# A change to a kernel

A Trainium2 kernel in Tile. Each change is traced through the code before it is run; then its result is given, and at the end why.

## The inputs

From the reference program:

~~~python
kernel_name = 'mk_sandwich_d2_jaxref_r8_d8c273'
~~~

The reference program's inputs, by name, type and shape:

~~~text
L0_attn_x: float32 [4, 1024, 128]
L0_attn_time_decay: float32 [128]
L0_attn_time_first: float32 [128]
L0_attn_time_shift: float32 [1, 1, 128]
L0_attn_Wk: float32 [128, 128]
L0_attn_Wv: float32 [128, 128]
L0_attn_Wr: float32 [128, 128]
L0_attn_Wck: float32 [512, 128]
L0_attn_Wcv: float32 [128, 512]
L0_attn_Wcr: float32 [128, 128]
L0_attn_ln1_w: float32 [128]
L0_attn_ln1_b: float32 [128]
L0_attn_ln2_w: float32 [128]
L0_attn_ln2_b: float32 [128]
L0_ffn_w_gate: float32 [16, 128]
L0_ffn_w1_e: float32 [16, 64, 128]
L0_ffn_w3_e: float32 [16, 64, 128]
L0_ffn_w2_e: float32 [16, 128, 64]
L0_ffn_w1_s: float32 [128, 128]
L0_ffn_w3_s: float32 [128, 128]
L0_ffn_w2_s: float32 [128, 128]
L1_attn_Wq: float32 [128, 128]
L1_attn_Wk: float32 [128, 128]
L1_attn_Wv: float32 [128, 128]
L1_attn_Wbeta: float32 [128, 32]
L1_attn_bbeta: float32 [32]
L1_attn_Wo: float32 [128, 128]
L1_attn_bo: float32 [128]
L1_attn_ln_gamma: float32 [128]
L1_attn_ln_beta: float32 [128]
L1_ffn_attn_norm_w: float32 [128]
L1_ffn_ffn_norm_w: float32 [128]
L1_ffn_wq: float32 [128, 128]
L1_ffn_wk: float32 [32, 128]
L1_ffn_wv: float32 [32, 128]
L1_ffn_wo: float32 [128, 128]
L1_ffn_gate_w: float32 [8, 128]
L1_ffn_expert_w: float32 [8, 128, 128]
~~~

## The kernel

This version passes the check below. Parts that the changes do not touch are left out, as marked.

~~~python
from collections import deque
from contextlib import ExitStack
import numpy as np
import concourse.bass as bass
import concourse.tile as tile
from concourse import mybir
from concourse.masks import make_causal_mask, make_identity
from concourse._compat import with_exitstack
FP = mybir.dt.float32
BF = mybir.dt.bfloat16
AF = mybir.ActivationFunctionType
ALU = mybir.AluOpType
AX = mybir.AxisListType
PSUM = bass.MemoryType.PSUM
P = 128
NB = 4
T = 1024
CH = 512
NH = T // CH
NBLK = T // P
# ... lines 21 to 25 left out
VI = {n: i for i, n in enumerate(VECS)}
def r3(ap, a):
    return ap.rearrange("p (a b) -> p a b", a=a)
@with_exitstack
def sandwich(ctx: ExitStack, tc: tile.TileContext, x, vecs, cmats, rope, wa, wb, wc, wd, out):
# ... lines 31 to 39 stand in the diff
    center, mean, selden = (cm[:, i * P : (i + 1) * P] for i in range(3))
    into = r3(cm[:, 3 * P :], 2)
# ... lines 42 to 46 left out
    xT = [const.tile([P, T], FP, name=f"xT{b}") for b in range(NB)]
    means = const.tile([P, NB, NBLK], FP, name="means")
# ... lines 49 to 57 left out
    wbt = pb.tile([P, 3 * 1024 + 3 * 128 + 16], FP, name="wbt")
# ... lines 59 to 68 left out
    eps5 = filled(1e-5, "eps5")
# ... lines 70 to 72 left out
    class Room:
        def __init__(self, pool, stage, bufs, sbuf=None, own=""):
            self.pool, self.stage, self.bufs, self.sbuf, self.own = pool, stage, bufs, sbuf, own
        def __call__(self, shape, name, dt=FP):
            return self.pool.tile(shape, dt, tag="mm" + self.stage, name=name, bufs=self.bufs)
        def scratch(self, tag, shape=(P, CH), bufs=2):
            return self.sbuf.tile(list(shape), FP, tag=tag + self.own, name=tag, bufs=bufs)
    def chunk(h):
        return slice(h * CH, (h + 1) * CH)
    def rstd(var, eps, scale=1.0, to=None):
        r = var if to is None else to
        nc.scalar.activation(r, var, AF.Ln, bias=eps, scale=scale)
        nc.scalar.activation(r, r, AF.Exp, scale=-0.5)
        return r
    def mean_square(pp, src, bias=0.0):
# ... lines 88 to 93 stand in the diff
        nc.scalar.activation(dst, dst, AF.Ln, bias=one)
        nc.scalar.activation(dst, dst, AF.Exp, scale=-1.0)
    def project(pp, lhsT, rhs, name):
        ps = pp([P, CH], name)
        nc.tensor.matmul(ps, lhsT=lhsT, rhs=rhs, start=True, stop=True)
        return ps
    def topk(vals, nb, n_e, k, restart, pool):
# ... lines 101 to 106 stand in the diff
        nc.vector.tensor_tensor(sel, vals, thr, op=ALU.is_gt)
# ... lines 108 to 113 stand in the diff
        flat = "p n e -> p (n e)"
        nc.vector.tensor_tensor_scan(
# ... lines 116 to 121 stand in the diff
        return sel
    def restarts(nb, n_e, pool, name):
# ... lines 124 to 127 left out
    def normalized(w, nb, n_e, plus, pool):
        s = pool.tile([P, nb, 1], FP, name="wsum")
        nc.vector.tensor_reduce(s, w, AX.X, ALU.add)
# ... lines 131 to 133 left out
        nc.vector.tensor_mul(w, w, s.to_broadcast([P, nb, n_e]))
    nfirst = const.tile([P, 1], FP, name="nfirst")
    nc.gpsimd.tensor_scalar_mul(nfirst, vec("time_first"), -1.0)
    def stage_a(b, pp):
# ... lines 138 to 141 left out
        x1 = buf("x1", (P, T))
        h2 = buf("h2", (P, T + 1))
# ... lines 144 to 152 left out
        def keep(t, which, h):
            if h + 1 < NH:
                nc.gpsimd.tensor_copy(carry[:, which : which + 1], t[:, CH : CH + 1])
        def sigmoid_steps(dst, src, plus=0.0):
            nc.vector.tensor_scalar(dst, src, plus, -41.0, ALU.add, ALU.max)
# ... lines 158 to 162 left out
        for h in range(NH):
# ... lines 164 to 172 left out
            pt = pp([P, CH], "x_t")
# ... lines 174 to 177 left out
            var = mean_square(pp, xT[b][:, c])
            yield
            rs = rstd(var, eps5, to=pp.scratch("rs"))
# ... lines 181 to 241 left out
            var = mean_square(pp, pc_)
            yield
            rs = rstd(var, eps5, to=pp.scratch("rs"))
# ... lines 245 to 250 left out
        for h in range(NH):
# ... lines 252 to 261 left out
            for j in range(4):
                kc = pa.tile([P, CH], FP, tag="kc", name="kc", bufs=4)
                nc.scalar.activation(kc, project(pp, wat[:, 3 + j, :], xx2, "kc_ps"), AF.Relu)
                nc.scalar.activation(kc, kc, AF.Square)
                kcs.append(kc)
# ... lines 267 to 270 left out
            yield from later_r
# ... lines 272 to 274 left out
            pc_ = project(pp, center, rc, "ln_c")
            var = mean_square(pp, pc_)
            yield
            rs = rstd(var, eps5, to=pp.scratch("rs"))
            yield
            nc.vector.tensor_mul(rc, pc_, rs)
            nc.gpsimd.tensor_add(xT[b][:, c], xT[b][:, c], rc)
            yield
    tri = pb.tile([P, 4, 4], FP, name="tri")
# ... lines 284 to 286 left out
    restart16 = restarts(NBLK, 16, pb, "restart16")
    w1 = r3(wbt[:, 0:1024], 8)
    w3 = r3(wbt[:, 1024:2048], 8)
    w2 = r3(wbt[:, 2048:3072], 8)
    w1s, w3s, w2s = (wbt[:, 3072 + i * P : 3072 + (i + 1) * P] for i in range(3))
    wgate = wbt[:, 3456:3472]
    def centered(w3d, n, pool, name):
        m = pool.tile([P, n, 1], FP, name=name, bufs=1)
        nc.vector.tensor_reduce(m, w3d, AX.X, ALU.add)
        nc.vector.tensor_scalar_mul(m, m, 1.0 / P)
        nc.gpsimd.tensor_sub(w3d, w3d, m.to_broadcast([P, n, P]))
    centered(w2, 8, pb, "w2mean")
    centered(w2s.unsqueeze(1), 1, pb, "w2smean")
    ready_b = {}
    def gates_b(b, pp):
# ... lines 302 to 311 stand in the diff
        for n in range(NBLK):
# ... lines 313 to 330 stand in the diff
        nc.vector.tensor_tensor(second, hi[:, :, 0], hi[:, :, 1], op=ALU.min)
        other = pb.tile([P, NBLK * 4], FP, name="other")
# ... lines 333 to 338 stand in the diff
        gt = pb.tile(shape, FP, name="gt")
        nc.vector.tensor_tensor(gt, theirs, mine, op=ALU.is_gt)
        ge = pb.tile(shape, FP, name="ge")
# ... lines 342 to 347 stand in the diff
        masked = pb.tile([P, NBLK, 16], FP, name="masked")
# ... lines 349 to 355 stand in the diff
        for h in range(NH):
# ... lines 357 to 404 stand in the diff
    wrot = const.tile([P, 2, P], FP, name="wrot", bufs=1)
    for i in range(2):
        src = wqk[i].rearrange("p (h a d) -> p h a d", a=2, d=4)
        dst = wrot[:, i, :].rearrange("p (h a d) -> p h a d", a=2, d=4)
        nc.gpsimd.tensor_copy(dst[:, :, 0, :], src[:, :, 1, :])
        nc.gpsimd.tensor_copy(dst[:, :, 1, :], src[:, :, 0, :])
    wbrep = const.tile([P, 2, P], FP, name="wbrep", bufs=1)
    for c in range(2):
        nc.gpsimd.tensor_copy(
            wbrep[:, c, :].rearrange("p (h d) -> p h d", d=8),
            wbeta[:, :, c : c + 1].to_broadcast([P, 16, 8]),
        )
    centered(wo_c.unsqueeze(1), 1, const, "womean")
# ... lines 418 to 420 left out
    with tc.tile_pool(name="pp0", bufs=1, space=PSUM) as pp0:
        for i, name in enumerate(("bo", "ln_beta")):
            ps = pp0.tile([P, 1], FP, name="less_ps", bufs=1)
            nc.tensor.matmul(ps, lhsT=center, rhs=vec(name), start=True, stop=True)
            nc.vector.tensor_copy(less[:, i : i + 1], ps)
    bo_c, beta_c = less[:, 0:1], less[:, 1:2]
    rope3 = rope.rearrange("p (a t) -> p a t", a=2)
    LAG = 8
# ... lines 429 to 442 stand in the diff
                return pc.tile([P, CH], FP, tag=f"st{i}", name=f"st{i}")
            tags = ["qs", "st0", "qs", "st1", "qs", "beta0", "qs", "st0", "qs", "st1", "beta1", "phi0"]
            tag = tags[own["n"] % len(tags)]
            own["n"] += 1
            return pc.tile([P, CH], FP, tag=tag, name=f"st{i}", bufs={"qs": 5, "st0": 2, "st1": 2}.get(tag, 1))
        behind_c = pc.tile([P, 2, 9], FP, tag="behind_c", name="behind_c")
        for h in range(NH):
            c = chunk(h)
            n2 = pc.tile([P, CH], FP, tag="n2", name="n2", bufs=1)
            if banks is None:
                phi = [pc.tile([P, CH], FP, tag=f"phi{i}", name=f"phi{i}", bufs=1) for i in range(2)]
                beta = [pc.tile([P, CH], FP, tag=f"beta{i}", name=f"beta{i}", bufs=1) for i in range(2)]
            else:
                phi = [
                    banks.tile([P, CH], FP, tag="q", name="q_phi"),
# ... lines 458 to 465 stand in the diff
            nc.vector.tensor_mul(n2, xT[b][:, c], rs)
            yield
            pv = project(pp, wv_c, n2, "v_ps")
            yield
            v = pc.tile([P, CH], FP, tag="o", name="v")
            nc.scalar.copy(v, pv)
            yield
            rows = dram.tile([P, CH], FP, tag="v", name="v_rows")
            nc.sync.dma_start(out=rows, in_=v)
            by_e = rows.rearrange("(h e) t -> e h t", e=8)
# ... lines 476 to 487 stand in the diff
                    pbt = beta[i]
                    nc.tensor.matmul(pbt, lhsT=wbrep[:, i, :], rhs=n2, start=True, stop=True)
                yield
                nc.gpsimd.tensor_add(u, u, w)
                nc.vector.tensor_scalar(beta[i], pbt, vec(f"bbeta{i}"), -41.0, ALU.add, ALU.max)
                yield
                nc.vector.tensor_scalar_min(w, u, 0.0)
                nc.scalar.activation(beta[i], beta[i], AF.Exp, scale=-1.0)
                nc.scalar.activation(beta[i], beta[i], AF.Ln, bias=one)
                yield
                nc.scalar.activation(w, w, AF.Exp)
                nc.scalar.activation(beta[i], beta[i], AF.Exp, scale=-1.0)
                yield
                nc.vector.scalar_tensor_tensor(phi[i], u, 0.0, w, op0=ALU.max, op1=ALU.add)
# ... lines 502 to 504 left out
            order = [8, 0, 1, 2, 3, 4, 5, 6, 7]
            values, kvs, sts, sums_e = {}, {8: k}, {}, {}
            def fetch(e):
                values[e] = pc.tile([P, CH], FP, tag="vrep", name="vrep", bufs=3)
                nc.sync.dma_start(out=values[e], in_=by_e[e].unsqueeze(1).to_broadcast([16, 8, CH]))
            def keyed(e):
                kvs[e] = pc.tile([P, CH], FP, tag="kv", name="kv")
                nc.gpsimd.tensor_mul(kvs[e], values.pop(e), k)
            def scan(e, i):
# ... lines 514 to 516 left out
                nc.vector.tensor_tensor_scan(
                    sts[e][i], beta[i], kvs[e], before if h else 0.0, op0=ALU.mult, op1=ALU.add,
                )
            def add(e):
                s0, s1 = sts.pop(e)
                if h + 1 < NH:
                    for i, st in enumerate((s0, s1)):
                        nc.scalar.copy(behind_c[:, i, e : e + 1], st[:, CH - 1 : CH])
                if banks is None:
                    sums_e[e] = [pc.tile([P, CH], FP, tag="qs", name="qs", bufs=5)]
                    nc.gpsimd.tensor_add(sums_e[e][0], s0, s1)
                else:
                    sums_e[e] = [s0, s1]
# ... lines 530 to 535 left out
            for n, e in enumerate(order + [None, None, None]):
# ... lines 537 to 545 left out
                if 1 <= n <= len(order):
                    add(order[n - 1])
                yield
                if 2 <= n <= len(order) + 1:
                    times_q(order[n - 2])
                yield
                if n == 3:
                    den = pp([P, CH], "den_ps")
                    parts = sums_e.pop(8)
                    for m, s_ in enumerate(parts):
                        nc.tensor.matmul(den, lhsT=selden, rhs=s_, start=(m == 0), stop=(m == len(parts) - 1))
                    yield
                    qz = pc.tile([P, CH], FP, tag="qz", name="qz", bufs=1)
                    nc.scalar.activation(qz, den, AF.Ln, bias=eps6)
                    nc.scalar.activation(qz, qz, AF.Exp, scale=-1.0)
                if n in ((7, 11) if banks is None else (6, 10)):
                    part = n // 8
                    pn = pp([P, CH], "num_ps")
                    four = [sums_e.pop(4 * part + e4) for e4 in range(4)]
                    for m in range(len(four[0])):
                        for e4 in range(4):
                            nc.tensor.matmul(
                                pn[32 * e4 : 32 * e4 + 32, :], lhsT=into[:, part, :], rhs=four[e4][m],
# ... lines 569 to 571 left out
                    o = pc.tile([P, CH], FP, tag="o", name="o")
                    nc.vector.tensor_mul(o, pn, qz)
                    os.append(o)
            yield
            po = pp([P, CH], "o_ps")
# ... lines 577 to 583 stand in the diff
            rs = rstd(var, eps5)
            yield
            nc.vector.tensor_mul(hh, hh, rs)
# ... lines 587 to 593 stand in the diff
            rs = rstd(var, eps5)
            yield
            nc.vector.tensor_mul(ho, ho, rs)
            yield
# ... lines 598 to 603 stand in the diff
    pp_c = ctx.enter_context(tc.tile_pool(name="pp1c", bufs=1, space=PSUM))
    banks_b, banks_a, banks_q = ExitStack(), ExitStack(), ExitStack()
    pp_b = banks_b.enter_context(tc.tile_pool(name="pp1b", bufs=1, space=PSUM))
    pp_a = banks_a.enter_context(tc.tile_pool(name="pp1a", bufs=1, space=PSUM))
    SIDE, BEHIND = 3, 12
    rooms_a = [Room(pp_a, "a", 3, pa, f"_{i}") for i in range(SIDE)]
    room_b = Room(pp_b, "b", 3, pb)
    running, waiting = [], list(range(NB))
    count = 0
    while running or waiting:
        if waiting and (len(running) == 0 or (len(running) < SIDE and count >= BEHIND)):
            b = waiting.pop(0)
            running.append(stage_a(b, rooms_a[b % SIDE]))
            count = 0
        running = [g for g in running if not next(g, True)]
        count += 1
    banks_a.close()
# ... lines 621 to 639 stand in the diff
    nc.gpsimd.tensor_copy(identb, ident)
    later = pk.tile([P, 4, P], BF, name="later")
# ... lines 642 to 644 left out
        nc.gpsimd.tensor_copy(later[:, k, :], m)
    wv_d, wo_d, wgate_d = wdt[:, 160:192], wdt[:, 192:320], wdt[:, 320:328]
# ... lines 647 to 659 stand in the diff
    moving = deque()
    now, due = [0], []
    def later_on(ticks, fn):
        due.append((now[0] + ticks, fn))
    def heads(b, h):
        c = chunk(h)
        if h == 0:
            vas[b] = pe.tile([P, NBLK, 4, 32], FP, tag="va", name="va")
# ... lines 668 to 674 stand in the diff
        n3 = n3s[b, h] = pe.tile([P, CH], FP, tag="n3", name="n3", bufs=4)
        a = pe.tile([P, CH], FP, tag="a", name="a", bufs=1)
        var = yield from mean_square_steps(room_f, xT[b][:, c])
        rs = rstd(var, eps5, to=room_f.scratch("rs"))
        both = rstd(var, eps11, scale=1.0 + 1e-6)
        yield
        nc.gpsimd.tensor_mul(n3, xT[b][:, c], rs)
# ... lines 682 to 701 stand in the diff
            nc.tensor.matmul(pv[:, j, :], lhsT=a[:, j * P : (j + 1) * P], rhs=wv_d, start=True, stop=True)
        yield
# ... lines 704 to 728 stand in the diff
        ms = pe.tile([P, 2, 16], FP, tag="ms", name="ms", bufs=3)
        def late(h0):
            sc = to_max([P, CH], "sm")
            view = r3(sc[:, : in_bank * n_s], in_bank)
# ... lines 733 to 739 stand in the diff
                view[:, :, n_s - P :], lhsT=identb, rhs=later[:, :in_bank, :], start=False, stop=True,
                skip_group_check=True,
            )
# ... lines 743 to 749 stand in the diff
            left = pe.tile([P, 16], FP, tag="ml", name="ml", bufs=3)
            top = ms[:, 0]
            if half:
# ... lines 753 to 757 left out
            def turned():
                pm = to_max([48, P], "m_ps", BF)
                nc.tensor.transpose(pm, mp.rearrange("p i h -> p (i h)"), identb)
                def kept():
                    mt = pe.tile([48, P], BF, tag="mt", name="mt", bufs=3)
                    nc.vector.tensor_copy(mt, pm)
                    def placed():
                        for k in range(3):
                            nc.sync.dma_start(
                                out=qr[KROWS + k : KROWS + k + 1, :, tb], in_=mt[16 * k : 16 * k + 16, :]
                            )
                    later_on(3, placed)
                later_on(1, kept)
            later_on(5, turned)
        units = [lambda h0=h0: late(h0) for h0 in range(0, 16, in_bank)]
        if half:
# ... lines 774 to 781 stand in the diff
                if (j, g) == (0, 0):
                    pavs[b, i] = pp([P, CH], "av")
                nc.tensor.matmul(
                    pavs[b, i][32 * g : 32 * g + 32, :], lhsT=va[:, j, g, :], rhs=pr, start=(j == 0), stop=(j == i),
                )
            if j == i:
                later_on(1, finish)
# ... lines 789 to 798 stand in the diff
                nc.gpsimd.affine_select(
                    out=every, in_=every, compare_op=ALU.is_ge, fill=0.0, base=0,
# ... lines 801 to 825 stand in the diff
        yield from wait_for_it()
        nc.scalar.activation(den, den, AF.Ln)
        nc.scalar.activation(den, den, AF.Exp, scale=-1.0)
        yield
        yield
        nc.gpsimd.tensor_mul(num, num, den)
# ... lines 832 to 838 stand in the diff
    def experts(b, h):
        yield from wait_for_it()
        yield from project_out(b, h)
# ... lines 842 to 860 stand in the diff
        yield
        nc.scalar.activation(lg, lg, AF.Exp)
        yield
        yield
        nc.vector.tensor_mul(sel, sel, lg)
        normalized(sel, 4, 8, 0.0, pd)
# ... lines 867 to 877 stand in the diff
        row = dram.tile([8, CH], FP, tag="row", name="row")
        nc.sync.dma_start(out=row, in_=comb)
# ... lines 880 to 912 stand in the diff
        yield
# ... lines 914 to 924 stand in the diff
        nc.sync.dma_start(
            out=out[b, h * CH : (h + 1) * CH, :].rearrange("(n p) c -> p n c", p=P), in_=last,
# ... lines 927 to 929 left out
    blocks = [(b, i) for b in range(NB) for i in range(NBLK)]
    def units_of(n):
        first = weighted(*blocks[n])
# ... lines 933 to 941 stand in the diff
            yield u
            while done < len(second) and (done + 1) * len(first) <= (k + 1) * len(second):
                yield second[done]
# ... lines 945 to 959 stand in the diff
            owed[0] = -1.0e9
    def tick():
        now[0] += 1
        while due and min(due, key=lambda d: d[0])[0] <= now[0]:
# ... lines 964 to 966 left out
        if moving and next(moving[0], True):
            moving.popleft()
        owed[0] += PER_TICK
# ... lines 970 to 1011 stand in the diff
        while held:
            held[0][0]()
            tick()
        while due or behind_it:
            tick()
def _constants():
# ... lines 1018 to 1026 left out
    freq = np.arange(T, dtype=np.float32)[:, None] * inv.astype(np.float32)[None, :]
    cos, sin = np.cos(freq).T, np.sin(freq).T
    rope = np.zeros((P, 2, T), np.float32)
# ... lines 1030 to 1033 left out
def _arrays(i):
# ... lines 1035 to 1045 left out
    def rows(w):
        return w.reshape(-1, P, w.shape[1]).transpose(1, 0, 2).reshape(P, -1)
    wa = [a[L0 + "Wk"].T, a[L0 + "Wv"].T, a[L0 + "Wr"].T, a[L0 + "Wck"].T, rows(a[L0 + "Wcv"].T), a[L0 + "Wcr"].T]
# ... lines 1049 to 1065 left out
def kernel(**inputs):
# ... lines 1067 to 1070 left out
    for name, a in _arrays(inputs).items():
        a = np.ascontiguousarray(a)
        arrays[f"in_{name}_dram"] = a
        args.append(nc.dram_tensor(f"in_{name}_dram", a.shape, mybir.dt.from_np(a.dtype), kind="ExternalInput").ap())
# ... lines 1075 to 1079 left out
~~~

## The check

Each version is built for the chip and then run in the instruction-level simulator with its race detector on. The run must end, and the outputs must be finite and agree with the reference within bounds. A version can fail by a data race, a semaphore race, a deadlock, NaN or inf, wrong values, a read of memory that it has not written, or a refusal by the build. The simulator fills memory that was never written with NaN and refuses most reads of bytes that still belong to an earlier tile. Tile gives a tile its slot at its first write; tiles of one tag take their slots in the order in which the code first writes them, while other ready work may be reordered; a deadlock over slots is found when the kernel is built.

## Change 1, to the kernel above

~~~diff
--- before.py
+++ after.py
@@ -31,9 +31,9 @@
     nc = tc.nc
     const = ctx.enter_context(tc.tile_pool(name="const", bufs=1))
     dram = ctx.enter_context(tc.tile_pool(name="dram", bufs=2, space=bass.MemoryType.DRAM))
-    for_a, for_b = ExitStack(), ExitStack()
+    for_a = ExitStack()
     pa = for_a.enter_context(tc.tile_pool(name="pa", bufs=1, side="left"))
-    pb = for_b.enter_context(tc.tile_pool(name="pb", bufs=1, side="right"))
+    pb = ctx.enter_context(tc.tile_pool(name="pb", bufs=1, side="right"))
     nc.scalar.preload_act_table_set("natural_log_exp_and_others")
     cm = const.tile([P, 3 * P + 64], FP, name="cm")
     nc.sync.dma_start(out=cm, in_=cmats)
@@ -88,6 +88,13 @@
         sq = pp.scratch("rs")
         nc.scalar.activation(sq, src, AF.Square, bias=bias)
         return project(pp, mean, sq, "ln_v")
+    def mean_square_steps(pp, src):
+        sq = pp.scratch("rs")
+        nc.scalar.activation(sq, src, AF.Square)
+        yield
+        ps = project(pp, mean, sq, "ln_v")
+        yield
+        return ps
     def sigmoid(dst, src, plus=0.0):
         nc.vector.tensor_scalar(dst, src, plus, -41.0, ALU.add, ALU.max)
         nc.scalar.activation(dst, dst, AF.Exp, scale=-1.0)
@@ -101,6 +108,7 @@
         v8 = pool.tile([P, nb, 8], FP, name="v8")
         for n in range(nb):
             nc.vector.max(out=v8[:, n, :], in_=vals[:, n, :])
+        yield
         shape = [P, nb, n_e]
         thr = v8[:, :, k - 1 : k].to_broadcast(shape)
         sel = pool.tile(shape, FP, name="sel")
@@ -108,6 +116,7 @@
         eq = pool.tile(shape, FP, name="eq")
         nc.vector.tensor_tensor(eq, vals, thr, op=ALU.is_equal)
         left = pool.tile([P, nb, 1], FP, name="left")
+        yield
         nc.vector.tensor_reduce(left, sel, AX.X, ALU.add)
         nc.vector.tensor_scalar(left, left, -1.0, float(k), ALU.mult, ALU.add)
         nth = pool.tile(shape, FP, name="nth")
@@ -116,6 +125,7 @@
             nth.rearrange(flat), restart.rearrange(flat), eq.rearrange(flat), 0.0,
             op0=ALU.mult, op1=ALU.add,
         )
+        yield
         nc.vector.tensor_tensor(nth, nth, left.to_broadcast(shape), op=ALU.is_le)
         nc.vector.tensor_mul(eq, eq, nth)
         nc.vector.tensor_add(sel, sel, eq)
@@ -302,10 +312,10 @@
         n1 = []
         ready_b[b] = n1, dram.tile([16, 8, T], FP, tag="rows", name="rows")
         for h in range(NH):
-            var = mean_square(pp, xT[b][:, chunk(h)])
-            yield
+            var = yield from mean_square_steps(pp, xT[b][:, chunk(h)])
             rs = rstd(var, eps5)
-            n1.append(pb.tile([P, CH], FP, tag="n1", name="n1", bufs=3))
+            yield
+            n1.append(pb.tile([P, CH], FP, tag="n1", name="n1", bufs=2))
             nc.vector.tensor_mul(n1[h], xT[b][:, chunk(h)], rs)
             yield
         pg = pp([P, NBLK, 16], "gate_ps")
@@ -313,18 +323,23 @@
             nc.tensor.matmul(
                 pg[:, n, :], lhsT=n1[n // 4][:, n % 4 * P : (n % 4 + 1) * P], rhs=wgate, start=True, stop=True
             )
-        yield
+            if n % 4 == 3:
+                yield
         s = pb.tile([P, NBLK, 16], FP, name="s")
         nc.vector.tensor_scalar_max(s, pg, -87.0)
+        yield
         nc.scalar.activation(s, s, AF.Exp, scale=-1.0)
+        yield
         nc.vector.tensor_scalar_add(s, s, 1.0)
         nc.vector.reciprocal(s, s)
+        yield
         pairs = s.rearrange("p n (a b) -> p (n a) b", b=2)
         hi = pb.tile([P, NBLK * 4, 2], FP, name="hi")
         lo = pb.tile([P, NBLK * 4, 2], FP, name="lo")
         flat = "p a b -> p (a b)"
         nc.vector.tensor_max(hi.rearrange(flat), pairs[:, :, 0], pairs[:, :, 1])
         nc.vector.tensor_tensor(lo.rearrange(flat), pairs[:, :, 0], pairs[:, :, 1], op=ALU.min)
+        yield
         best = pb.tile([P, NBLK * 4], FP, name="best")
         nc.vector.tensor_max(best, hi[:, :, 0], hi[:, :, 1])
         second = pb.tile([P, NBLK * 4], FP, name="second")
@@ -333,6 +348,7 @@
         nc.vector.tensor_max(other, lo[:, :, 0], lo[:, :, 1])
         nc.vector.tensor_max(second, second, other)
         nc.vector.tensor_add(best, best, second)
+        yield
         shape = [P, NBLK, 4, 4]
         mine = r3(best, NBLK).unsqueeze(3).to_broadcast(shape)
         theirs = r3(best, NBLK).unsqueeze(2).to_broadcast(shape)
@@ -342,6 +358,7 @@
         nc.vector.tensor_tensor(ge, theirs, mine, op=ALU.is_equal)
         nc.vector.tensor_mul(ge, ge, tri.unsqueeze(1).to_broadcast(shape))
         nc.vector.tensor_add(gt, gt, ge)
+        yield
         allowed = pb.tile([P, NBLK, 4], FP, name="allowed")
         nc.vector.tensor_reduce(allowed, gt, AX.X, ALU.add)
         nc.vector.tensor_single_scalar(allowed, allowed, 2.0, op=ALU.is_lt)
@@ -349,7 +366,8 @@
         m4 = masked.rearrange("p n (g e) -> p n g e", g=4)
         a4 = allowed.unsqueeze(3).to_broadcast(shape)
         nc.vector.tensor_mul(m4, s.rearrange("p n (g e) -> p n g e", g=4), a4)
-        sel = topk(masked, NBLK, 16, 4, restart16, pb)
+        sel = yield from topk(masked, NBLK, 16, 4, restart16, pb)
+        yield
         nc.vector.tensor_mul(sel, sel, s)
         normalized(sel, NBLK, 16, 1e-6, pb)
         yield
@@ -357,48 +375,60 @@
             pt = pp([16, CH], "comb_ps")
             for j in range(4):
                 nc.tensor.transpose(pt[:, j * P : (j + 1) * P], sel[:, h * 4 + j, :], ident)
-            comb = pb.tile([16, CH], FP, tag="comb", name="comb")
+            yield
+            comb = pb.tile([16, CH], FP, tag="gate", name="comb", bufs=3)
             nc.scalar.copy(comb, pt)
+            yield
             nc.sync.dma_start(
                 out=ready_b[b][1][:, :, chunk(h)], in_=comb.unsqueeze(1).to_broadcast([16, 8, CH])
             )
             yield
-    def stage_b(b, pp):
-        n1, rows = ready_b.pop(b)
-        pairs_of = rows.rearrange("(c e) k t -> c (e k) t", e=2)
-        for h in range(NH):
-            c = chunk(h)
-            py = pp([P, CH], "y_ps")
-            hid = []
-            def add_up(last):
-                w, a = hid.pop(0)
-                nc.tensor.matmul(py, lhsT=w, rhs=a, start=(w is w2s), stop=last)
-            for j in [8, 0, 1, 2, 3, 4, 5, 6, 7]:
-                shared = j == 8
-                pgate = project(pp, w1s if shared else w1[:, j, :], n1[h], "g_ps")
-                pup = project(pp, w3s if shared else w3[:, j, :], n1[h], "u_ps")
-                a = pb.tile([P, CH], FP, tag="hid", name="hid", bufs=4)
-                nc.vector.tensor_scalar_max(a, pgate, -41.0)
-                g = pb.tile([P, CH], FP, tag="g", name="g", bufs=2)
-                nc.scalar.activation(g, a, AF.Exp, scale=-1.0)
+    def gate_of(b, h, j):
+        gate = pb.tile([P, CH], FP, tag="gate", name="gate", bufs=3)
+        rows = ready_b[b][1].rearrange("(c e) k t -> c (e k) t", e=2)
+        nc.sync.dma_start(out=gate, in_=rows[j][:, chunk(h)].unsqueeze(1).to_broadcast([16, 8, CH]))
+        return gate
+    def stage_b(b, h, pp, bank_y):
+        n1, c = ready_b[b][0][h], chunk(h)
+        order = [8, 0, 1, 2, 3, 4, 5, 6, 7]
+        py = bank_y([P, CH], "y")
+        pgs, pups, acts, sigs = {}, {}, {}, {}
+        gates = {j: gate_of(b, h, j) for j in range(3)}
+        for n in range(len(order) + 3):
+            if n < len(order):
+                j = order[n]
+                pgs[n] = project(pp, w1s if j == 8 else w1[:, j, :], n1, "g_ps")
+            if n - 1 in acts:
+                g = sigs[n - 1] = pb.tile([P, CH], FP, tag="g", name="g", bufs=2)
+                nc.scalar.activation(g, acts[n - 1], AF.Exp, scale=-1.0)
                 nc.scalar.activation(g, g, AF.Ln, bias=one)
                 nc.scalar.activation(g, g, AF.Exp, scale=-1.0)
-                nc.vector.tensor_mul(a, pup, a)
-                if not shared:
-                    gate = pb.tile([P, CH], FP, tag="gate", name="gate", bufs=3)
-                    nc.sync.dma_start(out=gate, in_=pairs_of[j][:, c].unsqueeze(1).to_broadcast([16, 8, CH]))
-                    nc.gpsimd.tensor_mul(a, a, gate)
-                nc.vector.tensor_mul(a, a, g)
-                hid.append((w2s if shared else w2[:, j, :], a))
-                if len(hid) > 2:
-                    add_up(False)
-                yield
-            add_up(False)
-            add_up(True)
-            rs = rstd(mean_square(pp, py), eps5, to=pp.scratch("rs"))
-            nc.vector.tensor_mul(rs, py, rs)
-            nc.gpsimd.tensor_add(xT[b][:, c], xT[b][:, c], rs)
-            yield
+                nc.vector.tensor_mul(acts[n - 1], pups.pop(n - 1), acts[n - 1])
+            if n - 2 in sigs:
+                nc.vector.tensor_mul(acts[n - 2], acts[n - 2], sigs.pop(n - 2))
+            yield
+            if n < len(order):
+                acts[n] = pb.tile([P, CH], FP, tag="hid", name="hid", bufs=4)
+                nc.vector.tensor_scalar_max(acts[n], pgs.pop(n), -41.0)
+                pups[n] = project(pp, w3s if j == 8 else w3[:, j, :], n1, "u_ps")
+            if n >= 2 and n - 1 < len(order):
+                nc.gpsimd.tensor_mul(acts[n - 1], acts[n - 1], gates.pop(order[n - 1]))
+                if order[n - 1] + 3 < 8:
+                    gates[order[n - 1] + 3] = gate_of(b, h, order[n - 1] + 3)
+            if n >= 3:
+                j_ = order[n - 3]
+                nc.tensor.matmul(
+                    py, lhsT=w2s if j_ == 8 else w2[:, j_, :], rhs=acts.pop(n - 3),
+                    start=(n == 3), stop=(n - 3 == len(order) - 1),
+                )
+            yield
+        var = yield from mean_square_steps(pp, py)
+        rs = rstd(var, eps5, to=pp.scratch("rs"))
+        yield
+        nc.vector.tensor_mul(rs, py, rs)
+        yield
+        nc.gpsimd.tensor_add(xT[b][:, c], xT[b][:, c], rs)
+        yield
     wqk = [wct[:, i * P : (i + 1) * P] for i in range(2)]
     wv_c, wo_c = wct[:, 2 * P : 3 * P], wct[:, 3 * P : 4 * P]
     wbeta = wct[:, 4 * P :].rearrange("p (h c) -> p h c", c=2)
@@ -429,14 +459,7 @@
     def wait_for_it():
         for _ in range(LAG):
             yield
-    def mean_square_steps(pp, src):
-        sq = pp.scratch("rs")
-        nc.scalar.activation(sq, src, AF.Square)
-        yield
-        ps = project(pp, mean, sq, "ln_v")
-        yield
-        return ps
-    def stage_c(b, pp, banks=None):
+    def stage_c(b, pp, banks=None, then=None):
         own = {"n": 0}
         def state(i):
             if banks is None:
@@ -458,8 +481,9 @@
                     pc.tile([P, CH], FP, tag="phi1", name="phi1", bufs=1),
                 ]
                 beta = [banks.tile([P, CH], FP, tag=f"beta{i}", name=f"beta{i}_ps") for i in range(2)]
-            turn = pc.tile([P, 2, CH], FP, tag="turn", name="turn", bufs=1)
-            nc.sync.dma_start(out=turn, in_=rope3[:, :, c])
+            turn = [pc.tile([P, CH], FP, tag="vrep", name=f"turn{i}", bufs=3) for i in range(2)]
+            for i in range(2):
+                nc.sync.dma_start(out=turn[i], in_=rope3[:, i, c])
             var = yield from mean_square_steps(pp, xT[b][:, c])
             rs = rstd(var, eps5)
             yield
@@ -476,12 +500,12 @@
             for i in range(2):
                 straight = project(pp, wqk[i], n2, "qk_ps")
                 yield
-                u = pc.tile([P, CH], FP, tag="u", name="u", bufs=1)
-                w = pc.tile([P, CH], FP, tag="w", name="w", bufs=1)
-                nc.vector.tensor_mul(u, straight, turn[:, 0, :])
+                u = pc.tile([P, CH], FP, tag="kv", name="u")
+                w = pc.tile([P, CH], FP, tag="kv", name="w")
+                nc.vector.tensor_mul(u, straight, turn[0])
                 turned = project(pp, wrot[:, i, :], n2, "rot_ps")
                 yield
-                nc.vector.tensor_mul(w, turned, turn[:, 1, :])
+                nc.vector.tensor_mul(w, turned, turn[1])
                 if banks is None:
                     pbt = project(pp, wbrep[:, i, :], n2, "beta_ps")
                 else:
@@ -577,7 +601,7 @@
             for i in range(2):
                 nc.tensor.matmul(po, lhsT=wo_c, rhs=os[i], start=(i == 0), stop=(i == 1))
             yield
-            hh = pc.tile([P, CH], FP, tag="u", name="hh", bufs=1)
+            hh = pc.tile([P, CH], FP, tag="kv", name="hh")
             nc.vector.scalar_tensor_tensor(hh, po, bo_c, n2, op0=ALU.add, op1=ALU.add)
             yield
             var = yield from mean_square_steps(pp, hh)
@@ -587,7 +611,7 @@
             yield
             pg = project(pp, gcenter, hh, "g_ps")
             yield
-            ho = pc.tile([P, CH], FP, tag="w", name="ho", bufs=1)
+            ho = pc.tile([P, CH], FP, tag="kv", name="ho")
             nc.scalar.activation(ho, pg, AF.Identity, bias=beta_c)
             yield
             var = yield from mean_square_steps(pp, ho)
@@ -598,6 +622,8 @@
             yield
             nc.gpsimd.tensor_add(xT[b][:, c], xT[b][:, c], ho)
             yield
+            if then is not None:
+                yield from then(b, h)
     def whole(steps):
         for _ in steps:
             pass
@@ -621,19 +647,14 @@
     for_a.close()
     pc = ctx.enter_context(tc.tile_pool(name="pc", bufs=2, side="left", reuse_waits="tile"))
     room_c = Room(pp_c, "c", 2, pc)
-    def experts_b(b):
-        ahead = gates_b(b + 1, room_b) if b + 1 < NB else iter(())
-        for n, _ in enumerate(stage_b(b, room_b)):
-            if n in (3, 5) or 10 < n < 18:
-                next(ahead, None)
-        whole(ahead)
     pp_q = banks_q.enter_context(tc.tile_pool(name="pp1q", bufs=1, space=PSUM, reuse_waits="tile"))
     whole(gates_b(0, room_b))
-    experts_b(0)
+    for h in range(NH):
+        whole(stage_b(0, h, room_b, room_b))
     whole(stage_c(0, room_c, pp_q))
     pk = ctx.enter_context(tc.tile_pool(name="pk", bufs=1, side="left", reuse_waits="tile"))
     pe = ctx.enter_context(tc.tile_pool(name="pe", bufs=2, side="left", reuse_waits="tile"))
-    room_f = room_c
+    room_f, room_m = room_c, Room(pp_c, "c", 2, pb)
     wdt = pk.tile([P, 128 + 32 + 32 + 128 + 8], FP, name="wdt")
     nc.sync.dma_start(out=wdt, in_=wd[:, 0:328])
     identb = pk.tile([P, P], BF, name="identb")
@@ -647,13 +668,16 @@
     restart8 = restarts(4, 8, pk, "restart8")
     QSCALE = float(1.0 / np.sqrt(8).astype(np.float32))
     KROWS, ROWS = 72, 75
-    keys_r = [pk.tile([P, NH, 4, CH], BF, name=f"keys_r{i}") for i in range(2)]
+    keys_r = [pk.tile([P, 4, CH], BF, name=f"keys_r{i}") for i in range(3)]
     for kr in keys_r:
         nc.gpsimd.memset(kr[64:128], -1.0)
     def parts3(dst, src):
         nc.gpsimd.tensor_sub(src, src, dst[:, 0])
         nc.gpsimd.tensor_copy(dst[:, 1], src)
         nc.gpsimd.tensor_sub(dst[:, 2], src, dst[:, 1])
+    def keys_of(b, h):
+        return keys_r[(b * NH + h) % 3]
+    QT = 2 * P
     n3s, qrs, vas, drams, sums, pavs = {}, {}, {}, {}, {}, {}
     held = deque()
     behind_it = deque()
@@ -668,7 +692,7 @@
             nc.gpsimd.memset(vas[b], 0.0)
             nc.gpsimd.memset(vas[b][:, :, :, 8:9], 1.0)
             drams[b] = (
-                dram.tile([NH, 3, P, CH], BF, tag="dq", name="dq"),
+                dram.tile([T // QT, 3, P, QT], BF, tag="dq", name="dq"),
                 dram.tile([NH, 3, 32, CH], BF, tag="dk", name="dk"),
             )
         dq, dk = drams[b]
@@ -682,20 +706,22 @@
         nc.vector.scalar_tensor_tensor(a, xT[b][:, c], vec("attn_norm_w"), both, op0=ALU.mult, op1=ALU.mult)
         yield
         for w, n, scale, to, name in (
-            (wdt[:, 128:160], 32, 1.0, dk, "k"), (wdt[:, 0:128], P, QSCALE, dq, "q"),
+            (wdt[:, 128:160], 32, 1.0, [dk[h]], "k"), (wdt[:, 0:128], P, QSCALE, [dq[2 * h], dq[2 * h + 1]], "q"),
         ):
             ps = room_f([n, CH], name + "_ps")
             nc.tensor.matmul(ps, lhsT=w, rhs=a, start=True, stop=True)
             yield
             whole_ = pe.tile([n, CH], FP, tag="whole", name=name + "w", bufs=1)
-            part = pe.tile([n, 3, CH], BF, tag="part", name=name + "p", bufs=2)
+            part = pe.tile([n, 3, CH], BF, tag="part", name=name + "p", bufs=1)
             nc.scalar.activation(part[:, 0], ps, AF.Copy, scale=scale)
             nc.scalar.activation(whole_, ps, AF.Copy, scale=scale)
             yield
             parts3(part, whole_)
             yield
             yield
-            nc.sync.dma_start(out=to[h].rearrange("i p t -> p i t"), in_=part)
+            for n_, to_ in enumerate(to):
+                of_ = slice(n_ * CH // len(to), (n_ + 1) * CH // len(to))
+                nc.sync.dma_start(out=to_.rearrange("i p t -> p i t"), in_=part[:, :, of_])
             yield
         pv = room_f([P, 4, 32], "v_ps")
         for j in range(4):
@@ -704,25 +730,28 @@
         for j in range(4):
             nc.vector.tensor_copy(vas[b][:, h * 4 + j, :, 0:8], r3(pv[:, j, :], 4))
         yield
-    def spread(b, h):
-        dq, dk = drams[b]
-        kr = keys_r[b % 2]
-        qr = qrs[b, h] = pe.tile([P, 16, CH], BF, tag="qr", name="qr")
+    def spread_keys(b, h):
         for i in range(3):
             for j in range(3):
-                rows = slice(3 * i + j, KROWS, 9)
                 nc.sync.dma_start(
-                    out=kr[rows, h].rearrange("r g t -> r (g t)"),
-                    in_=dk[h, j].rearrange("(d g) t -> d (g t)", d=8),
+                    out=keys_of(b, h)[3 * i + j : KROWS : 9].rearrange("r g t -> r (g t)"),
+                    in_=drams[b][1][h, j].rearrange("(d g) t -> d (g t)", d=8),
                 )
+            yield
+    def spread_queries(b, n):
+        qr = qrs[b, n] = pe.tile([P, 16, QT], BF, tag="qr", name="qr", bufs=3)
+        for i in range(3):
+            for j in range(3):
                 nc.sync.dma_start(
-                    out=qr[rows].rearrange("r h t -> r (h t)"),
-                    in_=dq[h, i].rearrange("(d h) t -> d (h t)", d=8),
+                    out=qr[3 * i + j : KROWS : 9].rearrange("r h t -> r (h t)"),
+                    in_=drams[b][0][n, i].rearrange("(d h) t -> d (h t)", d=8),
                 )
-                yield
+                if j < 2:
+                    yield
+            yield
     def maxima(b, i):
-        qr, kr = qrs[b, i // 4], keys_r[b % 2]
-        tb = slice(i % 4 * P, (i % 4 + 1) * P)
+        qr = qrs[b, i // 2]
+        tb = slice(i % 2 * P, (i % 2 + 1) * P)
         half = i // 4
         n_s = (i % 4 + 1) * P
         in_bank = CH // n_s
@@ -733,7 +762,7 @@
             for k in range(in_bank):
                 h = h0 + k
                 nc.tensor.matmul(
-                    view[:, k, :], lhsT=qr[0:KROWS, h, tb], rhs=kr[0:KROWS, half, h // 4, 0:n_s],
+                    view[:, k, :], lhsT=qr[0:KROWS, h, tb], rhs=keys_of(b, half)[0:KROWS, h // 4, 0:n_s],
                     start=(k == 0), stop=False, skip_group_check=True,
                 )
             nc.tensor.matmul(
@@ -743,7 +772,9 @@
             nc.vector.tensor_reduce(ms[:, 0, h0 : h0 + in_bank], view, AX.X, ALU.max)
         def early(h):
             sc = to_max([P, CH], "sm")
-            nc.tensor.matmul(sc, lhsT=qr[0:KROWS, h, tb], rhs=kr[0:KROWS, 0, h // 4, :], start=True, stop=True)
+            nc.tensor.matmul(
+                sc, lhsT=qr[0:KROWS, h, tb], rhs=keys_of(b, 0)[0:KROWS, h // 4, :], start=True, stop=True
+            )
             nc.vector.tensor_reduce(ms[:, 1, h : h + 1], sc, AX.X, ALU.max)
         def rows():
             mp = pe.tile([P, 3, 16], BF, tag="mp", name="mp", bufs=3)
@@ -774,8 +805,9 @@
             units += [lambda h=h: early(h) for h in range(16)]
         return units + [rows]
     def weighted(b, i):
-        qr, kr, va = qrs[b, i // 4], keys_r[b % 2], vas[b]
-        tb = slice(i % 4 * P, (i % 4 + 1) * P)
+        qr, va = qrs[b, i // 2], vas[b]
+        tb = slice(i % 2 * P, (i % 2 + 1) * P)
+        ta = slice(i % 4 * P, (i % 4 + 1) * P)
         def products():
             for _ in range(4):
                 j, g, pr = held.popleft()[1:]
@@ -789,10 +821,10 @@
         def unit(j, g):
             sc = scores([P, CH], "sc")
             nc.tensor.matmul(
-                sc, lhsT=kr[0:ROWS, j // 4, g, j % 4 * P : (j % 4 + 1) * P], rhs=qr[0:ROWS, 4 * g : 4 * g + 4, tb],
+                sc, lhsT=keys_of(b, j // 4)[0:ROWS, g, j % 4 * P : (j % 4 + 1) * P], rhs=qr[0:ROWS, 4 * g : 4 * g + 4, tb],
                 start=True, stop=True,
             )
-            pr = pd.tile([P, CH], FP, tag="pr", name="pr", bufs=10)
+            pr = pd.tile([P, CH], FP, tag="pr", name="pr", bufs=9)
             nc.scalar.activation(pr, sc, AF.Exp)
             if j == i:
                 every = r3(pr, 4)
@@ -801,25 +833,25 @@
                     pattern=[[0, 4], [1, P]], channel_multiplier=-1,
                 )
             held.append((products, j, g, pr))
-            if len(held) > 7:
+            if len(held) > 6:
                 held[0][0]()
         def finish():
-            av = pd.tile([P, CH], FP, tag="avs", name="av_sb")
+            av = pd.tile([P, CH], FP, tag="avs", name="av_sb", bufs=1)
             nc.scalar.copy(av, pavs.pop((b, i)))
             if i % 4 == 0:
-                sums[b, i // 4] = dram.tile([4, 4, 9, CH], FP, tag="sums", name="sums")
+                sums[b, i // 4] = dram.tile([4, 4, 9, CH], FP, tag="sums", name="sums", bufs=4)
             to = sums[b, i // 4].rearrange("g r d t -> g d r t")
             def stored():
                 for g in range(4):
-                    nc.sync.dma_start(out=to[g][:, :, tb], in_=r3(av[32 * g : 32 * g + 9, :], 4))
+                    nc.sync.dma_start(out=to[g][:, :, ta], in_=r3(av[32 * g : 32 * g + 9, :], 4))
                 if i % 4 == 3:
                     behind_it.append(experts(b, i // 4))
             later_on(4, stored)
         return [lambda j=j, g=g: unit(j, g) for j in range(i + 1) for g in range(4)]
     def project_out(b, h):
         n3, of = n3s[b, h], sums.pop((b, h))
-        num = pd.tile([P, CH], FP, tag="share", name="num", bufs=3)
-        den = pd.tile([P, CH], FP, tag="every", name="den", bufs=4)
+        num = pb.tile([P, CH], FP, tag="hid", name="num", bufs=4)
+        den = pb.tile([P, CH], FP, tag="gate", name="den", bufs=3)
         heads_of = of.rearrange("g r d t -> (g r) d t")
         nc.sync.dma_start(out=den, in_=heads_of[:, 8:9].to_broadcast([16, 8, CH]))
         nc.sync.dma_start(out=num, in_=heads_of[:, 0:8])
@@ -832,7 +864,7 @@
         yield
         yield
         yield
-        po = room_f([P, CH], "wo_ps")
+        po = room_m([P, CH], "wo_ps")
         nc.tensor.matmul(po, lhsT=wo_d, rhs=num, start=True, stop=True)
         nc.vector.tensor_add(n3, po, n3)
         yield
@@ -842,19 +874,19 @@
         c = chunk(h)
         hT = n3s[b, h]
         n4 = pd.tile([P, CH], FP, tag="n4", name="n4", bufs=1)
-        var = yield from mean_square_steps(room_f, hT)
+        var = yield from mean_square_steps(room_m, hT)
         rs = rstd(var, eps6)
         yield
         nc.vector.scalar_tensor_tensor(n4, hT, vec("ffn_norm_w"), rs, op0=ALU.mult, op1=ALU.mult)
         yield
-        pg = room_f([P, 4, 8], "gate_ps")
+        pg = room_m([P, 4, 8], "gate_ps")
         for n in range(4):
             nc.tensor.matmul(pg[:, n, :], lhsT=n4[:, n * P : (n + 1) * P], rhs=wgate_d, start=True, stop=True)
         yield
         lg = pd.tile([P, 4, 8], FP, name="lg")
         nc.vector.tensor_copy(lg, pg)
         yield
-        sel = topk(lg, 4, 8, 2, restart8, pd)
+        sel = yield from topk(lg, 4, 8, 2, restart8, pd)
         top = pd.tile([P, 4, 1], FP, name="top")
         nc.vector.tensor_reduce(top, lg, AX.X, ALU.max)
         nc.vector.tensor_sub(lg, lg, top.to_broadcast([P, 4, 8]))
@@ -867,11 +899,11 @@
         yield
         yield
         yield
-        pt = room_f([8, CH], "comb_ps")
+        pt = room_m([8, CH], "comb_ps")
         for n in range(4):
             nc.tensor.transpose(pt[:, n * P : (n + 1) * P], sel[:, n, :], ident)
         yield
-        comb = pd.tile([8, CH], FP, tag="last", name="comb", bufs=1)
+        comb = pb.tile([8, CH], FP, tag="gate", name="comb", bufs=3)
         nc.scalar.copy(comb, pt)
         yield
         yield
@@ -880,33 +912,33 @@
         yield
         gates = []
         def spread_gate():
-            every = pd.tile([P, CH], FP, tag="every", name="every", bufs=4)
+            every = pb.tile([P, CH], FP, tag="gate", name="every", bufs=3)
             nc.sync.dma_start(out=every, in_=row[len(gates)].partition_broadcast(P))
             gates.append(every)
-        for e in range(4):
+        for e in range(3):
             spread_gate()
         yield from wait_for_it()
-        y = room_f([P, CH], "y")
+        y = room_y([P, CH], "y")
         nc.tensor.matmul(y, lhsT=center, rhs=hT, start=True, stop=False)
         shares = []
         def weigh():
-            shares.append(pd.tile([P, CH], FP, tag="share", name="share", bufs=3))
+            shares.append(pb.tile([P, CH], FP, tag="hid", name="share", bufs=4))
             nc.gpsimd.tensor_mul(shares[-1], n4, gates[len(shares) - 1])
-        weigh()
-        yield
-        weigh()
-        yield
+        for _ in range(2):
+            weigh()
+            spread_gate()
+            yield
         for e in range(8):
-            if 1 <= e < 5:
-                spread_gate()
             if e < 6:
                 weigh()
+            if len(gates) < 8:
+                spread_gate()
             yield
             nc.tensor.matmul(y, lhsT=wexp[:, e, :], rhs=shares[e], start=False, stop=(e == 7))
             yield
         nc.scalar.copy(n4, y)
         yield
-        var = yield from mean_square_steps(room_f, n4)
+        var = yield from mean_square_steps(room_m, n4)
         rs = rstd(var, eps5)
         yield
         nc.vector.tensor_mul(n4, n4, rs)
@@ -914,11 +946,11 @@
         nc.gpsimd.tensor_add(n4, n4, xT[b][:, c])
         yield
         yield
-        px = room_f([P, 4, P], "x_t")
+        px = room_m([P, 4, P], "x_t")
         for j in range(4):
             nc.tensor.transpose(px[:, j, :], n4[:, j * P : (j + 1) * P], ident)
         yield
-        last = pd.tile([P, 4, P], FP, tag="last", name="last", bufs=1)
+        last = pb.tile([P, 4, P], FP, tag="g", name="last", bufs=2)
         nc.vector.tensor_add(last, px, means[:, b, h * 4 : h * 4 + 4].unsqueeze(2).to_broadcast([P, 4, P]))
         for _ in range(4):
             yield
@@ -933,9 +965,9 @@
         second = []
         if n + AHEAD < len(blocks):
             b, i = blocks[n + AHEAD]
-            assert (b, i // 4) in qrs
             while moving:
                 whole(moving.popleft())
+            assert (b, i // 2) in qrs
             second = maxima(b, i)
         done = 0
         for k, u in enumerate(first):
@@ -945,15 +977,20 @@
                 done += 1
         yield from second[done:]
     ready = set()
+    def headed(b, h):
+        yield from heads(b, h)
+        ready.add((b, h))
     def front():
         for b in range(1, NB):
-            if b >= 2:
-                yield from stage_c(b, room_f)
-            for h in range(NH):
-                yield from heads(b, h)
-                ready.add((b, h))
+            yield from stage_c(b, room_f, then=headed)
+    def experts16(b):
+        if b not in ready_b:
+            yield from gates_b(b, room_m)
+        for h in range(NH):
+            if (b, h) not in ready_16:
+                yield from stage_b(b, h, room_m, room_y)
     coming = front()
-    PER_TICK, PER_TICK_BEHIND = 0.5, 0.85
+    PER_TICK, PER_TICK_BEHIND = 0.65, 0.85
     owed = [0.0, 0.0]
     def advance():
         if next(coming, True):
@@ -970,42 +1007,54 @@
         if owed[0] >= 1.0:
             owed[0] -= 1.0
             advance()
-        owed[1] = min(owed[1] + PER_TICK_BEHIND, 1.0)
+        owed[1] = min(owed[1] + PER_TICK_BEHIND, 1.9)
         if behind_it and owed[1] >= 1.0:
             owed[1] -= 1.0
             if next(behind_it[0], True):
                 behind_it.popleft()
     for h in range(NH):
         whole(heads(0, h))
-        whole(spread(0, h))
-    for b in range(1, NB):
-        experts_b(b)
-    whole(stage_c(1, room_c, pp_q))
+        whole(spread_keys(0, h))
+        for n in range(2 - h):
+            whole(spread_queries(0, n + 2 * h))
+    ready_16 = {(1, 0)}
+    whole(gates_b(1, room_b))
+    whole(stage_b(1, 0, room_b, room_b))
     banks_q.close()
     banks_b.close()
-    for_b.close()
     pd = ctx.enter_context(tc.tile_pool(name="pd", bufs=2, side="right", reuse_waits="tile"))
-    pm, ps, pav = (
-        ctx.enter_context(tc.tile_pool(name="pp2" + n, bufs=1, space=PSUM, reuse_waits="tile")) for n in "msd"
+    pm, ps, pav, py_ = (
+        ctx.enter_context(tc.tile_pool(name="pp2" + n, bufs=1, space=PSUM, reuse_waits="tile")) for n in "msdy"
     )
-    to_max, scores, pp = Room(pm, "m", 3), Room(ps, "s", 2), Room(pav, "d", 1)
+    to_max, scores, pp, room_y = Room(pm, "m", 2), Room(ps, "s", 2), Room(pav, "d", 1), Room(py_, "y", 1)
     wexp = pd.tile([P, 8, P], FP, name="wexp", bufs=1)
     nc.sync.dma_start(out=wexp, in_=wd[:, 328:].rearrange("p (e o) -> p e o", e=8))
     centered(wexp, 8, pd, "wmean")
     with tc.manual_schedule():
+        for b in (1, 2):
+            behind_it.append(experts16(b))
         for n in range(AHEAD):
             for u in maxima(*blocks[n]):
                 u()
                 tick()
         for n, (b, i) in enumerate(blocks):
-            if i == 0 and b:
-                while (b, 1) not in ready:
+            if i == 0:
+                while (b, 1) not in ready and b:
                     advance()
-                later_on(8, lambda b=b: moving.append(spread(b, 1)))
+                if b:
+                    later_on(6, lambda b=b: moving.append(spread_keys(b, 1)))
+                    later_on(6, lambda b=b: moving.append(spread_queries(b, 2)))
+            if i == 2:
+                later_on(4, lambda b=b: moving.append(spread_queries(b, 3)))
             if i == 5 and b + 1 < NB:
                 while (b + 1, 0) not in ready:
                     advance()
-                moving.append(spread(b + 1, 0))
+                moving.append(spread_keys(b + 1, 0))
+                moving.append(spread_queries(b + 1, 0))
+            if i == 6 and b + 3 < NB:
+                behind_it.append(experts16(b + 3))
+            if i == 6 and b + 1 < NB:
+                later_on(4, lambda b=b: moving.append(spread_queries(b + 1, 1)))
             for u in units_of(n):
                 u()
                 tick()
~~~

### Trace

**Step 1. Hunks in order.**
- `pb` moves from `for_b` to `ctx`, so it lives to the end.
- `mean_square_steps` moves up. `topk` becomes a generator with three yields.
- `gates_b`: yields added, `n1` bufs 3 to 2, `comb` in tag "gate" (3).
- `stage_b(b, h, pp, bank_y)` becomes a per-half pipeline over tags hid (4), g (2), gate (3).
- `stage_c`: `turn` goes to "vrep", `u`/`w`/`hh`/`ho` to "kv"; `then` is called per half.
- `keys_r`: three tiles `[P,4,CH]`. `qr`: `[P,16,256]`, bufs 3. `dq`: `[4,3,P,256]`. `part` bufs 1.
- `held` limit 6, `pr` bufs 9, `avs` bufs 1, `sums` bufs 4.
- Experts use `room_m`, `room_y` and `pb` tags.
- Pacing: `PER_TICK` 0.65, cap 1.9; `experts16` enters `behind_it`; `to_max` bufs 2, new bank `py_`.

**Step 2. Names and generators.** Both `topk` callers now use `yield from`. `room_m` is set before `experts16` runs; `room_y` and `ready_16` are assigned before `behind_it` is first advanced. `for_b.close()` is gone together with `for_b`. All new names resolve.

**Step 3. PSUM count.** Middle phase: `pp1c` 2, `pp1b` 3, and `pp1q` with "q", "beta0", "beta1". Its buffer numbers are printed as 1 each, so the total is 8. Last phase: 2 + 2 + 2 + 1 + 1 = 8. It fits 8 banks exactly.

**Step 4. `stage_b` slots.** Trip n=0 writes pg0, then act0 and pup0. Trip n=3 writes act3 before `acts.pop(0)` is read: hid holds acts 0 to 3, four of four. `g` holds sigs n-1 and n-2, two of two. Gates 0 to 2 are fetched; at n=2 gate 0 is multiplied before gate 3 is fetched, three of three. The last trip, n=11, pops act 8 with `stop=True`. With `room_b`, py, pup[n] and pg[n+1] fill three slots, and pup[n] is read before the next is written. These tags hold.

**Step 5. Does tag "mmc" run out?** `room_f` and `room_m` share two banks. Front keeps one tile across a yield, for example `straight`. `stage_b` keeps pup[n] across a yield, then emits `pgs[n] = project(...)` before `pups.pop(n - 1)` is read. That is three tiles for two slots, briefly. The PE write must wait for a release. The release is the VectorE product, whose inputs are the earlier act and pup; ScalarE's exp reads that act too. None of them needs the new pg, and no older instruction on VectorE or ScalarE needs it either. So no engine cycle closes; the cost is a stall. The line is `nc.vector.tensor_mul(acts[n - 1], pups.pop(n - 1), acts[n - 1])`. How `manual_schedule` treats a write ahead of its release is not printed, and this stays a residual risk.

**Step 6. `qr` rotation.** Before the loop: (0,0), (0,1), (0,2). At block 2 plus 4 ticks, (0,3) takes (0,0)'s slot, whose blocks 0 and 1 are issued. At block 5, (1,0) takes (0,1)'s, used by blocks 2 and 3. At block 6 plus 4, (1,1) takes (0,2)'s. At (1,0) plus 6, (1,2) takes (0,3)'s. The assert now follows `whole(moving.popleft())`. With a lookahead up to three blocks, (0,3) is wanted at block 3, when it has been queued. `AHEAD` itself is left out; the old schedule queued block (b+1,0) at i=5 with its assert ahead of `whole(moving.popleft())`, which admits at most two.

**Step 7. Key rotation.** (1,1) writes `keys_r[0]`, last read as (0,0); this starts in block (1,0), after all of b=0. (2,0) writes `keys_r[1]` at (1,5), while 2 and 0 are in use. (2,1) writes 2, formerly (1,0), after b=1. Rows 72 to 74 keep -1 from the memset; the slice `3 * i + j : KROWS : 9` gives eight rows, below 72. Nothing live is overwritten.

**Step 8. DRAM layouts.** For q, `to` is `dq[2h]`, `dq[2h+1]` with `of_` 0:256 and 256:512. `dq[n, i]` as `(d h) t -> d (h t)` is [8, 4096], matching 16 × 256. Keys are [8, 2048] on both sides. The first spreads read dq[0], dq[1] after heads(0,0) and dq[2] after heads(0,1). Shapes agree.

**Step 9. Does `stage_c` read `xT` too early?** `stage_b(1,1)` has 24 + 5 = 29 yields, about 35 ticks at 0.85. Front needs its whole first half plus heads, over 70 steps or 108 ticks, before reading xT[1]'s second half. experts16(2) ends near tick 140; front reaches b=2 no earlier than about 230. experts16(3) is queued at (0,6), after experts(0,0), and ends near tick 350; front reaches b=3 no earlier than about 450. Values are in time.

**Step 10. Could `va` deadlock?** heads(b,0) memsets `va`, two slots, on GpSimd. If emitted before b-2's last diagonal `affine_select`, that queue would block itself. With C yields per `stage_c` half and about 16 per heads, heads(3,0) starts near step 5C + 64, and b=1 ends near tick 630 to 650, that is step 410 to 422 at 0.65. This needs C around 70 or more. The printed yields give about 58; lines 502-504, 537-545 and 569-571 are left out, and one yield per trip of the 12-trip loop would reach about 70. Thin, but not shown broken.

**Step 11. `stage_c` tags.** `u` and `w` fill "kv" and are read by phi before the next pair; `hh` and `ho` come after all scans. `turn` takes two of three "vrep" slots and is last read before any fetch. Both close at `nc.vector.scalar_tensor_tensor(phi[i], u, 0.0, w, ...)` and the order of the code.

**Step 12. `held` and `pr`.** Seven entries trigger a pop of four, all of one j. At most seven `pr` live in nine slots. `finish` runs one tick later, while the next products need four more units, so the single `pp` slot is free by then; `stored`, which reads `avs`, is emitted before the next `finish`.

**Step 13. Space.** Saved against the old last phase: pc 8192, keys 4096, qr 8192, part 3072, pd 20480, in all 44032. Kept `pb`: 13888 + n1 4096 + gate 6144 + g 4096 + hid 8192 + rs 4096 + about 5568 of small tiles, near 46080. Net growth over that phase is about 2 KiB. The printed tiles put the total near 212.5 thousand bytes, and the Trainium skill's SBUF page leaves about 208 KiB, 212992, usable. Const lines are left out, so the total cannot be closed; no overflow is shown.

**Step 14. Weighing.** No printed line shows a wrong index, a stale read or an unordered access. The riskiest new access is the shared "mmc" bank, closed by the independent VectorE product in Step 5. A slot deadlock from pacing comes next, then space. The forecast is a pass, with a slot deadlock as the likeliest failure.

Verdict before the run: it passes the check (chance of passing: 62 in 100).

### Result

The version passed the check.

## Why change 1 passed

A near version deadlocked:

~~~text
DeadlockException: Deadlock detected!
Tile n3_7778 (needed by I-7789, InstTensorTensor from kernel.py::705) is waiting for a slot of tag 'n3' (without tag= or offset=, a tile's tag is its name) of pool 'pe' (bufs=4); all of that tag's slots are held by n3_2185, n3_3978, n3_5227, n3_6596.
Tile qp_7804 (needed by I-7805, InstActivation from kernel.py::716) is waiting for a slot of tag 'part' of pool 'pe' (bufs=1); all of that tag's slots are held by kp_7794.
If the tiles on a line above must be live at the same time, raise bufs= for their tag or give some of them another tag.
  line 1125, in kernel: with tile.TileContext(nc) as tc:
~~~

From that version to this one:

~~~diff
--- before.py
+++ after.py
@@ -991,5 +991,5 @@
                 yield from stage_b(b, h, room_m, room_y)
     coming = front()
-    PER_TICK, PER_TICK_BEHIND = 0.5, 0.85
+    PER_TICK, PER_TICK_BEHIND = 0.65, 0.85
     owed = [0.0, 0.0]
     def advance():
@@ -1008,5 +1008,5 @@
             owed[0] -= 1.0
             advance()
-        owed[1] = min(owed[1] + PER_TICK_BEHIND, 1.0)
+        owed[1] = min(owed[1] + PER_TICK_BEHIND, 1.9)
         if behind_it and owed[1] >= 1.0:
             owed[1] -= 1.0
~~~

The tag that ran out in the near version is "n3", with four slots. `heads` writes one tile per `(b, h)`, and the slot frees only after `experts(b, h)` last reads `hT`, in the matmul with `lhsT=center, rhs=hT`. The fifth tile must therefore trail the experts waiting in `behind_it`.

The cap decides how fast they run. With 1.0, credit goes 0.85, then 1.0, one step is taken, and 0 remains: one step per two ticks, so 0.85 never takes effect. With 1.9, nothing is cut off while the queue holds work, and the rate is 0.85. `PER_TICK` rose only from 0.5 to 0.65, and in the near version the `while ... not in ready: advance()` loops drove the front on beyond its 0.5, so the drain went from slower than the front to faster than it.

The near version's message fits the slower drain: `n3_7778` waits while four older tiles hold every slot. By the spacing of the tile numbers it is likely the tile of (2, 1), waiting for `experts(0, 1)` behind the `experts16` work. The "part" line likely follows: `parts3`, which `kp_7794` needs, comes after that `n3` product on GpSimd.

The earlier kernel had 0.5 and cap 1.0 safely, most likely because `experts_b` ran before the loop and `behind_it` held only `experts`. The rule, that a tile waits for its tag's slot, comes from the message. Raising only one of the two numbers was not run.

The trace in hindsight. Step 14 decided the forecast: it called the "mmc" bank the riskiest access, but named "a slot deadlock as the likeliest failure". Step 9 used the effective 0.85 rate correctly, but no step asked what the cap of 1.9 does or followed `n3`, the tag that broke in the near version; Step 10 tested `va` instead.

Step 10 guessed at yields in left-out lines, Step 13's total rested on unprinted `const` lines, and Step 5 left `manual_schedule` open. The pass settles for the build and the simulator that "mmc", `va` and space hold here; it settles nothing about a chip.

To carry over. When work is moved into a tick-paced queue whose items free slots, compute the effective rate after the credit cap, then compare it with the producer of every tag the queue frees.
